# A change to a kernel

A Trainium2 kernel in raw Bass. Each change is traced through the code before it is run; then its result is given, and at the end why.

## The inputs

From the reference program:

~~~python
kernel_name = 'mk_lm_tower_d1_tok_ids768_r4_d7879d'
~~~

The reference program's inputs, by name, type and shape:

~~~text
x: int32 [8, 256]
L0_tok_emb_table: float32 [50257, 64]
L0_tok_spos0: float32 [3, 64]
L0_tok_spos1: float32 [3, 64]
L0_attn_gamma_in: float32 [192]
L0_attn_beta_in: float32 [192]
L0_attn_W_in: float32 [192, 768]
L0_attn_conv_w: float32 [384, 3]
L0_attn_conv_b: float32 [384]
L0_attn_x_proj_w: float32 [2, 384, 44]
L0_attn_dt_w: float32 [2, 12, 384]
L0_attn_dt_b: float32 [2, 384]
L0_attn_A_log: float32 [2, 384, 16]
L0_attn_D_skip: float32 [2, 384]
L0_attn_merge_w: float32 [2]
L0_attn_gamma_out: float32 [384]
L0_attn_beta_out: float32 [384]
L0_attn_W_out: float32 [384, 192]
L0_ffn_router_w: float32 [8, 192]
L0_ffn_probe_w: float32 [24, 192]
L0_ffn_router_emb: float32 [8, 24]
L0_ffn_fatigue: float32 [8]
L0_ffn_energy: float32 [8]
L0_ffn_w_fast1: float32 [8, 192, 768]
L0_ffn_w_slow1: float32 [8, 192, 768]
L0_ffn_h_fast1: float32 [8, 192, 768]
L0_ffn_m_gate1: float32 [8]
L0_ffn_b1: float32 [8, 768]
L0_ffn_w_fast2: float32 [8, 768, 192]
L0_ffn_w_slow2: float32 [8, 768, 192]
L0_ffn_h_fast2: float32 [8, 768, 192]
L0_ffn_m_gate2: float32 [8]
L0_ffn_b2: float32 [8, 192]
~~~

## The kernel

This version passes the check below. Parts that the changes do not touch are left out, as marked.

~~~python
import concourse.bass as bass
from concourse import mybir
from contextlib import ExitStack
FP32 = mybir.dt.float32
BF16 = mybir.dt.bfloat16
I32 = mybir.dt.int32
U32 = mybir.dt.uint32
ALU = mybir.AluOpType
ACT = mybir.ActivationFunctionType
AX = mybir.AxisListType
P = 128
BATCH, SEQ = 8, 256
TOK = BATCH * SEQ
TILES = TOK // P
SUB = 64
NPOS = 3
C = 192
KT, KC = 2, C // 2
DI = 384
DB = DI // P
NS = 16
RANK = 12
GT = 512
NG = TOK // GT
TG = GT // P
SG = GT // SEQ
# ... lines 27 to 33 stand in the diff
RC = E + DR + 1 + E
EPS = 1e-5
CH_CONV, CH_CB, CH_DTB, CH_ALOG, CH_D = 0, 3, 4, 6, 38
CH = 40
SHIFT = P.bit_length() - 1
# ... lines 39 to 43 left out
GATE_W = 2 * TG * DI
class Steps:
    def __init__(self, eng, sem, base=0):
        self.eng, self.sem, self.base, self.n = eng, sem, base, 0
    def __call__(self, ins):
        ins.then_inc(self.sem, 1)
# ... lines 50 to 52 left out
    def then(self, ins):
        self(ins)
        self.wait()
def build(nc, tok, emb, spos, pos, chan, w_in, gb_in, xproj, dt_w, gb_out, w_out, merge, w_route, emb_t,
          energy, fatigue, gates12, b1, b2, wf1, ws1, hf1, wf2, ws2, hf2, gates_dram, b_rows, x_rows, y_rows, out):
    ctx = ExitStack()
    with ctx:
        def sb(name, shape, dt=FP32):
            return ctx.enter_context(nc.sbuf_tensor(name, shape, dt))
        def sem(name):
            return ctx.enter_context(nc.semaphore(name))
        tok_sb = sb("tok_sb", [P, TILES], I32)
# ... lines 65 to 70 left out
        gb_in_sb = sb("gb_in_sb", [KC, KT, 2])
        merge_sb = sb("merge_sb", [P, 2])
        row_scale = sb("row_scale", [96, 1])
        w_route_sb = sb("w_route_sb", [KC, KT, RC])
# ... lines 75 to 78 left out
        b2_sb = sb("b2_sb", [E, C])
        eps_sb = sb("eps_sb", [P, 1])
        zeros = sb("zeros", [P, QN, SG])
# ... lines 82 to 86 left out
        before = sb("before", [P, P])
# ... lines 88 to 94 left out
        ln_in = sb("ln_in", [P, TILES, C])
        ln_flat = ln_in[:].rearrange("p a b -> p (a b)")
        resid = sb("resid", [P, TILES, C])
        stats = sb("stats", [P, TILES, 6])
        mv = sb("mv", [P, TILES, 2])
        rs = sb("rs", [P, TILES])
        mv2 = sb("mv2", [P, TILES, 2])
        rs2 = sb("rs2", [P, TILES])
        nt1 = sb("nt1", [P, TILES])
# ... lines 104 to 115 left out
        used = [0]
        def cut(shape, dt=FP32, parts=P):
            n = 1
            for s in shape:
                n *= s
            words = n if dt != BF16 else n // 2
            assert used[0] + words <= ARENA, used[0]
            v = arena[0:parts, used[0]:used[0] + words]
            used[0] += words
            if dt != FP32:
                v = v.bitcast(dt)
            if len(shape) == 2:
                v = v.rearrange("p (a b) -> p a b", b=shape[1])
            if len(shape) == 3:
                v = v.rearrange("p (a b c) -> p a b c", b=shape[1], c=shape[2])
            if len(shape) == 4:
                v = v.rearrange("p (a b c d) -> p a b c d", b=shape[1], c=shape[2], d=shape[3])
            return v
        u_all = [cut([DB, GT]) for _ in range(NG)]
        y_all = [m.rearrange("p a b -> p (a b)").rearrange("p (t d) -> p t d", d=DI) for m in u_all]
        temps = used[0]
        dt_all = [[cut([DB, GT]) for _ in range(2)] for _ in range(NG)]
        c_all = cut([NG, GT], BF16, parts=96)
        fronts = used[0]
        b_bc = [cut([QN, GT]) for _ in range(2)]
        decay = [cut([QN, GT]) for _ in range(DECAYS)]
        state = [cut([QN, GT]) for _ in range(STATES)]
        prod = [cut([QN, GT]) for _ in range(2)]
        dtu = [ln_flat[:, DB * GT * d:DB * GT * (d + 1)].rearrange("p (b t) -> p b t", b=DB) for d in range(2)]
        used[0] = temps
        conv = [cut([DB, GT]) for _ in range(2)]
        sz = [cut([TG, DI]) for _ in range(2)]
        gate_in = [cut([2, TG, DI]) for _ in range(2)]
        used[0] = fronts
        w_in_sb = cut([KT, 2 * DI], parts=KC)
        pos_sb = cut([2, C])
        spos_sb = cut([2, NPOS, SUB])
        w_probe = cut([C], parts=DR)
        w_x = cut([DB, P])
        dt_w_sb = cut([DI], parts=64)
        gb_out_sb = cut([2, DI])
        after_params = used[0]
        rows = cut([TILES, SUB])
        sel_d = cut([TILES, 2, NPOS])
        sel_e = cut([TILES, 2, NPOS])
        sel_w = cut([TILES, 2, NPOS])
# ... lines 162 to 176 stand in the diff
        HOT_B, HOT_A = TOP * TILES * P // 2, TOP * TILES * SLOTS
        hot_b = slot_flat[:, 0:HOT_B].bitcast(BF16).rearrange("p (a b) -> p a b", b=P)
        hot_a = slot_flat[:, HOT_B:HOT_B + HOT_A].bitcast(BF16).rearrange("p (a h b) -> p a h b", b=SLOTS, h=2)
        is_slot = slot_flat[:, HOT_B + HOT_A:HOT_B + 2 * HOT_A].rearrange("p (a b) -> p a b", b=SLOTS)
        w1_at = used[0]
        w1 = cut([E, KT, H], parts=KC + 1)
        w2_at = used[0]
        w2 = cut([E, HB, C])
        raw1 = [cut([KT, H], parts=KC) for _ in range(3)]
        raw2 = [cut([HB, C]) for _ in range(3)]
        slot_x_t = [cut([KT, P], parts=KC + 1) for _ in range(2)]
        x_cur = [cut([C]) for _ in range(2)]
        routed = cut([TILES, RC])
        w_out_sb = cut([DB, C])
        rt = {n: cut([TILES, E]) for n in ("a", "b", "logit", "top", "hot0", "hot1", "gate", "f")}
        rt_i = cut([TILES, E], U32)
        rt_sq = cut([TILES, DR])
        tables = used[0]
        rt_1 = {n: sb("rt1_" + n, [P, TILES]) for n in ("n2", "n", "m", "r", "tp", "d", "e", "s", "g0", "g1")}
        w2_flat = w2.rearrange("p a b c -> p (a b c)")
        def y_back(g):
            return w2_flat[:, TG * TOP * C * g:TG * TOP * C * (g + 1)].rearrange("p (t c) -> p t c", t=TG)
        LATE = E // 2
        used[0] = w1_at + LATE * KT * H
        gate_even, gate_odd = (cut([2, TG, DI]) for _ in range(2))
        assert used[0] <= w2_at
        used[0] = temps
        gate_back = [cut([2, TG, DI]), gate_odd, gate_even, gate_odd]
        used[0] = w2_at + LATE * HB * C
        y_t = [cut([DB, GT]) for _ in range(2)]
        x_g = [cut([TG, C]) for _ in range(2)]
        assert used[0] <= w2_at + E * HB * C
        x_g_t = [ln_flat[0:KC, KT * GT * i:KT * GT * (i + 1)].rearrange("p (k t) -> p k t", k=KT) for i in range(2)]
# ... lines 210 to 215 left out
        used[0] = tables
        B2_BANKS, B2_AT = (3, 4, 5, 6, 7, 0, 1, 2), P
        where_f, slot_f, place_f = (cut([TOP, TILES]) for _ in range(3))
        where_i, slot_i, place_i = (cut([TOP, TILES], I32) for _ in range(3))
        past = cut([SLOTS, E], parts=1)
        past_n = cut([SLOTS], parts=1)
        slot_expert = cut([SLOTS], I32, parts=1)
        cnt_i, cnt_s = (cut([E], I32) for _ in range(2))
        n_slots, end_slot, base_row = (cut([E]) for _ in range(3))
# ... lines 225 to 228 left out
        src_row = cut([SLOTS], I32)
        dst_row = cut([SLOTS], I32)
        ps = ctx.enter_context(nc.psum_tensor("ps", [P, 8, 512], FP32))
        Y, BCAST = 0, 3
        y_ps = ps[:, Y:Y + DB, :].rearrange("p a b -> p (a b)")
# ... lines 234 to 240 stand in the diff
        s_setup_v = sem("setup_vector")
        v_step = sem("vector_step")
        a_step = sem("scalar_step")
        p_step = sem("pool_step")
        s_sel_d = sem("select_logits_ready")
        s_sel_e = sem("select_exp_ready")
        s_sel_w = sem("select_weights_ready")
        s_cp = sem("row_copied")
        s_mix1 = sem("second_mix_ready")
        s_ln = sem("variance_ready")
        s_rstd = sem("rstd_ready")
        s_lnin = sem("ln_in_ready")
        s_res = sem("resid_ready")
        s_nega = sem("decay_rate_exp_ready")
        s_xn = sem("xn_ready")
        s_xn_ps = sem("xn_transposed")
        s_xn_t = sem("xn_t_ready")
        s_xi = sem("xi_ready")
        s_z = sem("z_ready")
        s_sz = sem("sz_ready")
        s_conv = sem("conv_ready")
        s_u = sem("u_ready")
# ... lines 263 to 343 left out
        FRONT_LOADS, PAR_LOADS = 2, 22
# ... lines 345 to 350 left out
        def _(sp):
            sp.dma_start(tok_sb[:], tok).then_inc(s_tok, 16)
            sp.dma_start(spos_sb.rearrange("p a b c -> p (a b c)"), spos.to_broadcast([P, 2 * NPOS * SUB])).then_inc(s_front, 16)
            sp.dma_start(pos_sb, pos).then_inc(s_front, 16)
            sp.wait_ge(s_setup_v, 1)
            loads = [(chan_sb[:], chan), (w_in_sb, w_in), (gb_in_sb[:], gb_in),
                     (dt_w_sb[0:RANK, :], dt_w[0]), (dt_w_sb[32:32 + RANK, :], dt_w[1]),
                     (merge_sb[:], merge.to_broadcast([P, 2])),
                     (gb_out_sb.rearrange("p a b -> p (a b)"), gb_out.to_broadcast([P, 2 * DI]))]
            for d in range(2):
                loads.append((row_scale[64 + NS * d:64 + NS * (d + 1), :], merge[:, d:d + 1].to_broadcast([NS, 1])))
                for at, first, n in ((32 * d, 0, RANK), (64 + NS * d, RANK, NS), (96 + NS * d, RANK + NS, NS)):
                    loads.append((w_x[:, :, at:at + n], xproj[:, d, :, first:first + n]))
            loads += [(w_route_sb[:, :, 0:E + DR], w_route), (emb_t_sb[:], emb_t[0:DR, 0:E]), (w_probe, emb_t[0:DR, E:E + C]),
                      (energy_sb[:], energy.to_broadcast([P, E])), (fatigue_sb[:], fatigue.to_broadcast([P, E])),
                      (mg_sb[:].rearrange("p a b -> p (a b)"), gates12.to_broadcast([P, 2 * E])),
                      (b2_sb[:], b2)]
            assert len(loads) == PAR_LOADS, len(loads)
            for dst, src in loads:
                sp.dma_start(dst, src).then_inc(s_par, 16)
# ... lines 371 to 383 left out
            def load_b(G, d):
                sp.dma_start(b_bc[d].rearrange("p n t -> p (n t)"),
                             b_rows[d, bass.ds(QN * G, QN), :].rearrange("(o n) t -> o (n t)", o=1).to_broadcast([P, QN * GT])).then_inc(s_b_ld[d], 16)
# ... lines 387 to 400 left out
            def load_first(e):
                for k, src in enumerate((wf1, ws1, hf1)):
                    sp.dma_start(raw1[k], src[bass.ds(e, 1), :, :, :].rearrange("e p a b -> (e p) a b")).then_inc(s_raw1, 16)
            def load_second(e):
                for k, src in enumerate((wf2, ws2, hf2)):
                    sp.dma_start(raw2[k], src[bass.ds(e, 1), :, :, :].rearrange("e p a b -> (e p) a b")).then_inc(s_raw2, 16)
# ... lines 407 to 415 left out
            for g in range(NG):
                sp.dma_start(y_back(g), y_rows[TOP * GT * g:TOP * GT * (g + 1), :].rearrange("(t p k) c -> p t (k c)", p=P, k=TOP)).then_inc(s_back[g], 16)
            for g in range(NG):
                sp.wait_ge(s_final, g + 1)
                sp.dma_start(out[GT * g:GT * (g + 1), :].rearrange("(t p) c -> p t c", p=P), resid[:, TG * g:TG * (g + 1), :]).then_inc(s_store, 16)
            sp.wait_ge(s_store, 16 * NG)
        @block.gpsimd
        def _(pool):
            g_ = nc.gpsimd
            st = Steps(pool, p_step)
# ... lines 426 to 432 stand in the diff
            g_.affine_select(out=ident[:], in_=ident[:], compare_op=ALU.not_equal, fill=1.0, base=0,
                             pattern=[[-1, P]], channel_multiplier=1).then_inc(s_ident, 1)
            for r in range(3):
                st.then(g_.affine_select(out=pick[:], in_=pick[:], compare_op=ALU.not_equal, fill=1.0, base=-32 * r,
                                         pattern=[[-1, 32]], channel_multiplier=1))
            st(g_.memset(before[:], 1.0))
            st(g_.iota(iota_i[:], pattern=[[1, E]], base=0, channel_multiplier=0))
            st(g_.iota(iota_pi[:], pattern=[[1, P]], base=0, channel_multiplier=0))
            st(g_.iota(row_ii[:], pattern=[[1, TOP], [TOP * P, TILES]], base=1, channel_multiplier=TOP))
            st(g_.iota(spare_i[:], pattern=[[P, SLOTS]], base=TOP * TOK + 1, channel_multiplier=1))
# ... lines 443 to 466 stand in the diff
                if g >= 2:
                    pool.wait_ge(s_gate_st[g % 2], 16)
                for i in range(2):
                    last = g_.tensor_tensor(gate_in[g % 2][:, i], sz[g % 2], gb_out_sb[:, i:i + 1, :].to_broadcast([P, TG, DI]), ALU.mult)
                last.then_inc(s_gate_in, 1)
            for n in range(2 * NG):
                pool.wait_ge(s_c, n + 1)
                g_.tensor_tensor(sp_pos[n % SP], sp_pos[n % SP], sp_w[n % SP], ALU.subtract).then_inc(s_rc, 1)
            pool.wait_ge(s_dt, 2 * NG)
            with pool.Fori(0, NG) as g:
                for q in range(NQ):
                    for k in range(PER_QUAD):
                        i = PER_QUAD * q + k
                        d, blk = divmod(k, DB)
# ... lines 481 to 484 left out
                        g_.tensor_tensor(state[i % STATES], dtu[d][:, blk:blk + 1, :].to_broadcast([P, QN, GT]),
                                         b_bc[d], ALU.mult).then_inc(s_in, 1)
            def combine(e):
                for raw, w, parts, row, loaded, made in ((raw1, w1, KC, 0, s_raw1, s_w1), (raw2, w2, P, 1, s_raw2, s_w2)):
                    f, s, h = (m.rearrange("p a b -> p (a b)") for m in raw)
                    n = w.shape[2] * w.shape[3]
                    flat = w.rearrange("p e a b -> p (e a b)")[0:parts]
                    pool.wait_ge(loaded, 48 * (e + 1))
                    st.then(g_.tensor_tensor(s, s, mg_sb[0:parts, row, e:e + 1].to_broadcast([parts, n]), ALU.mult))
                    st.then(g_.tensor_tensor(s, s, f, ALU.add))
                    g_.tensor_tensor(flat[:, n * e:n * (e + 1)], s, h, ALU.add).then_inc(made, 1)
            def gather(first, end):
                for s in range(first, end):
                    g_.indirect_dma_start(out=slot_rows[:, s, :], out_offset=None, in_=x_rows,
                                          in_offset=bass.IndirectOffsetOnAxis(ap=src_row[:, s:s + 1].bitcast(U32), axis=0)).then_inc(s_gather, 16)
# ... lines 500 to 512 left out
            for s in range(SLOTS):
                pool.wait_ge(s_y, s + 1)
                g_.indirect_dma_start(out=y_rows, out_offset=bass.IndirectOffsetOnAxis(ap=dst_row[:, s:s + 1].bitcast(U32), axis=0),
                                      in_=slot_rows[:, s, :], in_offset=None).then_inc(s_scatter, 16)
            pool.wait_ge(s_scatter, 16 * SLOTS)
        @block.vector
        def _(dve):
# ... lines 520 to 527 left out
            def moments(src, t0, n, m, done):
                for t in range(n):
                    st(v.bn_stats(stats[:, t0 + t, :], src(t)))
                st.wait()
                for t in range(n):
                    last = v.bn_aggr(m[:, t0 + t, :], stats[:, t0 + t, :])
                last.then_inc(done, 1)
            def newton(t0, n, m, root):
                var, r, a, b = m[:, t0:t0 + n, 1], root[:, t0:t0 + n], nt1[:, t0:t0 + n], nt2[:, t0:t0 + n]
                st.then(v.tensor_tensor(a, r, r, ALU.mult))
# ... lines 538 to 584 stand in the diff
                for t in range(TG):
                    i = g * TG + t
                    last = v.tensor_scalar(xn[g % 2][:, t, :], ln_in[:, i, :], rs2[:, i:i + 1], None, ALU.mult)
                last.then_inc(s_xn, 1)
            def constants():
# ... lines 590 to 597 left out
                st(v.tensor_copy(row_id[:], row_ii[:]))
                st(v.tensor_copy(spare[:], spare_i[:]))
                st.then(v.tensor_scalar(row_lo_i[:], row_ii[:], 63, None, ALU.bitwise_and))
                st.then(v.tensor_copy(row_lo[:], row_lo_i[:]))
                st(v.tensor_tensor(row_hi[:], row_id[:], row_lo[:], ALU.subtract))
# ... lines 603 to 620 stand in the diff
                    if g >= 2:
                        dve.wait_ge(s_u, DB * (g - 2) + blk + 1)
                    cv = conv[g % 2][:, blk, :].rearrange("p (s t) -> p s t", t=SEQ)
                    bank = ps[:, 2 + blk, :]
                    xi = bank.rearrange("p (s t) -> p s t", t=SEQ)
                    st.then(v.tensor_scalar(conv[g % 2][:, blk, :], bank, chan_sb[:, blk, 1:2], chan_sb[:, blk, CH_CB:CH_CB + 1],
                                            ALU.mult, ALU.add))
                    st.then(v.scalar_tensor_tensor(cv[:, :, 1:SEQ], xi[:, :, 0:SEQ - 1], chan_sb[:, blk, 0:1],
                                                   cv[:, :, 1:SEQ], ALU.mult, ALU.add))
# ... lines 630 to 639 stand in the diff
            def split_c(g):
                hi, mid, lo = c_parts[g % 2]
                bank = ps[96:P, 0, :]
                dve.wait_ge(s_lb_ps, g + 1)
                if g >= 2:
                    dve.wait_ge(s_stack[g % 2], 48)
                st.then(v.tensor_copy(hi, bank))
                st.then(v.tensor_tensor(c_rest, bank, hi, ALU.subtract))
                st.then(v.tensor_copy(mid, c_rest))
                v.tensor_tensor(lo, c_rest, mid, ALU.subtract).then_inc(s_split, 1)
            def correction(n):
# ... lines 651 to 653 left out
                v.scalar_tensor_tensor(w, w, -1.0, e, ALU.add, ALU.subtract).then_inc(s_c, 1)
            def dt_sum(n):
                dt = dt_all[n // 2][n % 2]
                dve.wait_ge(s_l, n + 1)
                dve.wait_ge(s_rc, n + 1)
                v.tensor_tensor(dt, sp_pos[n % SP], dt, ALU.add).then_inc(s_dt, 1)
            def times_u(g, d):
                words = DB * GT
# ... lines 662 to 667 stand in the diff
                        dve.wait_ge(s_split, n // 2)
                    split_c(n // 2)
                correction(n)
# ... lines 671 to 677 stand in the diff
                    times_u(0, 1)
            dve.sem_inc(s_mul, MUL0)
            dve.sem_inc(s_scan, PER_QUAD)
            dt_sum(2 * NG - 1)
            dve.wait_ge(s_dt, 2 * NG)
# ... lines 683 to 716 left out
            def gate_y(g):
                dve.wait_ge(s_gate_ld[g], 16)
                for t in range(TG):
                    i = TG * g + t
                    st(v.scalar_tensor_tensor(y_all[g][:, t, :], y_all[g][:, t, :], mv[:, i, 0:1], gate_back[g][:, 0, t, :],
                                              ALU.subtract, ALU.mult))
                st.wait()
                for t in range(TG):
                    i = TG * g + t
                    last = v.scalar_tensor_tensor(y_all[g][:, t, :], y_all[g][:, t, :], rs[:, i:i + 1], gate_back[g][:, 1, t, :],
                                                  ALU.mult, ALU.add)
                last.then_inc(s_yn, 1)
            def add_layer(g):
                dve.wait_ge(s_o_ps, g + 1)
                part = resid[:, TG * g:TG * (g + 1), :]
                v.tensor_tensor(part.rearrange("p (a b) c -> p a (b c)", b=2), part.rearrange("p (a b) c -> p a (b c)", b=2),
                                ps[:, 3:5, 0:2 * C], ALU.add).then_inc(s_added, 1)
                dve.wait_ge(s_added, g + 1)
                moments(lambda t: resid[:, TG * g + t, :], TG * g, TG, mv2, s_ln2)
            def norm_x(g):
                dve.wait_ge(s_rstd2, g + 1)
                newton(TG * g, TG, mv2, rs2)
# ... lines 739 to 741 left out
                for t in range(TG):
                    i = TG * g + t
                    last = v.tensor_scalar(x_g[g % 2][:, t, :], resid[:, i, :], mv2[:, i, 0:1], rs2[:, i:i + 1], ALU.subtract, ALU.mult)
# ... lines 745 to 748 left out
            v.tensor_copy(w_route_sb[:, :, E + DR + 1:RC], ps[0:KC, 7, E:(1 + KT) * E].rearrange("p (k e) -> p k e", k=KT)).then_inc(s_wr, 1)
            dve.wait_ge(s_rstd_y, 1)
            newton(0, TG * (NG - 1), mv, rs)
            gate_y(0)
            dve.wait_ge(s_yv, NG)
            moments(lambda t: y_all[NG - 1][:, t, :], TG * (NG - 1), TG, mv, s_ln_y)
            for g in range(NG):
                if g + 1 == NG - 1:
                    dve.wait_ge(s_rstd_y, 2)
                    newton(TG * (NG - 1), TG, mv, rs)
# ... lines 759 to 766 left out
            st(v.tensor_reduce(rt_1["n2"][:], rt_sq, AX.X, ALU.add))
# ... lines 768 to 773 left out
            st(v.reciprocal(rt_1["r"][:], rt_1["m"][:]))
            st(v.reciprocal(gain_1[:], gain_r[:]))
            st(v.tensor_scalar(rt_1["tp"][:], routed[:, :, E + DR], 0.02 / C, None, ALU.mult))
            st(v.tensor_scalar(gain_p[:], gain[:], 1.0, None, ALU.add))
            st(v.tensor_tensor(bias_e[:], energy_sb[:], fatigue_sb[:], ALU.subtract))
            st.wait()
            def by_tile(m):
                return m[:].unsqueeze(2).to_broadcast([P, TILES, E])
# ... lines 782 to 796 left out
            v.tensor_tensor(rt_1["d"][:], rt["top"][:, :, 1], rt["top"][:, :, 0], ALU.subtract).then_inc(s_gd, 1)
            st.wait()
            st.then(v.tensor_copy(rt["f"], rt_i))
            st(v.tensor_tensor(rt["hot0"], by_expert(iota_e), rt["f"][:, :, 0:1].to_broadcast([P, TILES, E]), ALU.is_equal))
            st(v.tensor_tensor(rt["hot1"], by_expert(iota_e), rt["f"][:, :, 1:2].to_broadcast([P, TILES, E]), ALU.is_equal))
# ... lines 802 to 805 left out
            st.then(v.reciprocal(rt_1["g0"][:], rt_1["s"][:]))
# ... lines 807 to 816 left out
            st.then(v.tensor_scalar(cnt_i, run_tot[:, :, TILES - 1], float(P - 1), None, ALU.add))
# ... lines 818 to 820 left out
            st(v.tensor_tensor(past, iota_p[0:1, 0:SLOTS].unsqueeze(2).to_broadcast([1, SLOTS, E]),
                               end_slot[0:1, :].unsqueeze(1).to_broadcast([1, SLOTS, E]), ALU.is_ge))
            st.then(v.tensor_tensor(base_row, end_slot, n_slots, ALU.subtract))
            st(v.tensor_scalar(base_row, base_row, float(P), None, ALU.mult))
            st.then(v.tensor_tensor(offs, run_tot, tot, ALU.subtract))
            st.then(v.tensor_tensor(offs, offs, base_row.unsqueeze(2).to_broadcast([P, E, TILES]), ALU.add))
# ... lines 827 to 832 left out
            for k in range(TOP):
                st(v.tensor_reduce(where_f[:, k, :], picked[k], AX.X, ALU.add))
            st.then(v.tensor_reduce(past_n, past, AX.X, ALU.add))
            st(v.tensor_scalar(slot_expert, past_n, float(E - 1), None, ALU.min))
# ... lines 837 to 841 left out
            def each(m, n):
                return m.rearrange("p k t -> p (k t)").unsqueeze(2).to_broadcast([P, TOP * TILES, n])
            st.then(v.tensor_tensor(is_slot, iota_p[:, 0:SLOTS].unsqueeze(1).to_broadcast([P, TOP * TILES, SLOTS]), each(slot_f, SLOTS), ALU.is_equal))
            for h, part in enumerate((row_hi, row_lo)):
                st(v.tensor_tensor(hot_a[:, :, h, :], is_slot, each(part[:], SLOTS), ALU.mult))
            v.tensor_tensor(hot_b, iota_p[:].unsqueeze(1).to_broadcast([P, TOP * TILES, P]), each(place_f, P), ALU.is_equal).then_inc(s_place, 1)
# ... lines 848 to 857 left out
            for i in range(2):
                last = v.memset(slot_x_t[i][KC:KC + 1, KT - 1, :], 1.0)
            last.then_inc(s_one, 1)
            for first, bank, n in ((5, 0, 3), (0, 3, 5)):
                part = resid[:, 2 * first:2 * (first + n), :].rearrange("p (a b) c -> p a (b c)", b=2)
                last = v.tensor_tensor(part, part, ps[:, bank:bank + n, B2_AT:B2_AT + 2 * C], ALU.add)
# ... lines 864 to 868 left out
            def keep(s):
                dve.wait_ge(s_o2, s + 1)
                row = slot_rows[:, bass.ds(s, 1), :].rearrange("p a c -> p (a c)") if not isinstance(s, int) else slot_rows[:, s, :]
                v.tensor_copy(row, ps[:, 3, 0:C]).then_inc(s_y, 1)
# ... lines 873 to 878 left out
            for g in range(NG):
# ... lines 880 to 882 left out
                for k in range(TOP):
                    for t in range(TG):
                        i = g * TG + t
                        last = v.scalar_tensor_tensor(resid[:, i, :], y_back(g)[:, t, C * k:C * k + C], rt_1[f"g{k}"][:, i:i + 1],
                                                      resid[:, i, :], ALU.mult, ALU.add)
# ... lines 888 to 893 left out
        def _(act):
            a = nc.scalar
            a.preload_act_table_set("natural_log_exp_and_others")
            st = Steps(act, a_step)
            def rstd(t0, n, m, root, ready, k, done):
                act.wait_ge(ready, k)
# ... lines 900 to 940 stand in the diff
                    act.wait_ge(s_b_st[g % 2], 32)
                a.activation(lb[g % 2], ps[0:96, 0, :], ACT.Copy, scale=row_scale[:]).then_inc(s_lb, 1)
            a.preload_act_table_set("natural_log_exp_and_others")
            keep_lb(0)
            for g in range(NG):
                for d in range(2):
# ... lines 947 to 949 left out
                    if n == 0:
                        act.wait_ge(s_u, NG * DB)
# ... lines 952 to 957 left out
                    for blk in range(DB):
                        act.wait_ge(s_dt_ps, DB * n + blk + 1)
                        bias = chan_sb[:, blk, CH_DTB + d:CH_DTB + d + 1]
                        bank = ps[:, DT_BANK + DB * d + blk, :]
                        st(a.activation(dt[:, blk, :], bank, ACT.Abs, bias=bias))
                        a.activation(sp_pos[n % SP][:, blk, :], bank, ACT.Relu, bias=bias).then_inc(s_pos, 1)
                    st.wait()
                    a.activation(sp_e[n % SP], dt, ACT.Exp, scale=-1.0).then_inc(s_e, 1)
# ... lines 966 to 968 left out
                    a.activation(dt, sp_e[n % SP], ACT.Ln, bias=1.0).then_inc(s_l, 1)
            def exps(k, g, G):
                d, blk = divmod(k, DB)
# ... lines 972 to 975 left out
                for n in range(QN):
                    q = G - NQ * g
                    scale = neg_a[:, blk, d, bass.ds(q * QN + n, 1)]
                    a.activation(out_b[:, n, :, lo:hi], src[:, :, lo:hi], ACT.Exp, scale=scale)
                a.activation(out_b[:, :, :, 0 if d == 0 else SEQ - 1], zeros[:], ACT.Copy).then_inc(s_decay, 1)
            def keep_y(g):
                act.wait_ge(s_sum, SUM0 + NQ * PER_QUAD * (g + 1))
                for t in range(TG):
                    last = a.activation(y_all[g][:, t, :], y_ps[:, DI * t:DI * (t + 1)], ACT.Copy, accum_out=y_sum[:, TG * g + t:TG * g + t + 1])
                last.then_inc(s_yv, 1)
            def moments_y(g):
                tiles = slice(TG * g, TG * (g + 1))
                act.wait_ge(s_yv, g + 1)
                st(a.activation(mv[:, tiles, 0], y_sum[:, tiles], ACT.Copy, scale=1.0 / DI))
                st.then(a.activation(y_neg[:, tiles], y_sum[:, tiles], ACT.Copy, scale=-1.0 / DI))
                for t in range(TG):
                    i = TG * g + t
                    st(a.activation(ps[:, 7, P:P + DI], y_all[g][:, t, :], ACT.Square, bias=y_neg[:, i:i + 1], accum_out=y_sq[:, i:i + 1]))
                    st.wait()
                a.activation(mv[:, tiles, 1], y_sq[:, tiles], ACT.Copy, scale=1.0 / DI).then_inc(s_ln_y, 1)
# ... lines 996 to 999 left out
            for g in range(NG):
# ... lines 1001 to 1006 left out
                if g == NG - 1:
                    rstd(0, TG * g, mv, rs, s_ln_y, g, s_rstd_y)
# ... lines 1009 to 1018 left out
            rstd(TG * (NG - 1), TG, mv, rs, s_ln_y, NG, s_rstd_y)
            def keep_y_t(g):
# ... lines 1021 to 1023 left out
                a.activation(y_t[g % 2], ps[:, 0:DB, :], ACT.Copy).then_inc(s_yt, 1)
# ... lines 1025 to 1027 left out
            def route(g):
                act.wait_ge(s_xg, g + 1)
                act.dma_start(x_rows[GT * g:GT * (g + 1), :].rearrange("(t p) c -> p t c", p=P), x_g[g % 2]).then_inc(s_xs[g % 2], 16)
# ... lines 1031 to 1033 left out
                a.activation(x_g_t[g % 2], ps[0:KC, 5:5 + KT, :], ACT.Copy).then_inc(s_xg_t, 1)
            def keep_routed(g):
                act.wait_ge(s_r_ps, g + 1)
                a.activation(routed[:, TG * g:TG * (g + 1), :],
                             ps[:, 7, :].rearrange("p (t c) -> p t c", t=TG)[:, :, 0:RC], ACT.Copy).then_inc(s_r, 1)
            keep_y_t(0)
            for g in range(NG):
# ... lines 1041 to 1044 left out
                rstd(TG * g, TG, mv2, rs2, s_ln2, g + 1, s_rstd2)
# ... lines 1046 to 1054 left out
            act.dma_start(w1[KC:KC + 1, :, 1, :], b1).then_inc(s_bias, 16)
# ... lines 1056 to 1060 left out
            a.activation(rt_1["e"][:], rt_1["d"][:], ACT.Exp).then_inc(s_ge, 1)
            for part in range(4):
                act.wait_ge(s_gt_ps, part + 1)
                a.activation(gate_t[:, GT * part:GT * (part + 1)], ps[0:E, 3 + part, :], ACT.Copy).then_inc(s_gt, 1)
            def copy_x(s, half):
# ... lines 1066 to 1068 left out
                a.activation(x_cur[half], slot_rows[:, bass.ds(s, 1), :].rearrange("p a c -> p (a c)"), ACT.Copy).then_inc(s_xc, 1)
            def keep_x_t(s, half):
# ... lines 1071 to 1073 left out
                a.activation(slot_x_t[half][0:KC], ps[0:KC, 2, 0:KT * P].rearrange("p (k t) -> p k t", t=P), ACT.Copy).then_inc(s_xt, 1)
# ... lines 1075 to 1095 left out
        def _(pe):
            t_ = nc.tensor
            mm = t_.matmul
            def transpose(o, src, parts, start=True):
                return mm(o, src, ident[0:parts, 0:parts], start=start, stop=True, is_transpose=True, skip_group_check=True)
            pe.wait_ge(s_ident, 1)
            pe.wait_ge(s_par, 16 * (PAR_LOADS))
            def norm_transposes(g):
                pe.wait_ge(s_xn, g + 1)
                for t in range(TG):
# ... lines 1106 to 1130 stand in the diff
                    pe.wait_ge(s_lb, g)
                    pe.wait_ge(s_split, g)
                for blk in range(DB):
                    last = mm(ps[:, 0, :], w_x[:, blk, :], u_all[g][:, blk, :], start=blk == 0, stop=blk == DB - 1)
                last.then_inc(s_lb_ps, 1)
            projections(0)
            pe.wait_ge(s_conv, NG * DB)
            pe.wait_ge(s_sz, NG * TG)
            for g in range(NG):
                pe.wait_ge(s_lb, g + 1)
                for d in range(2):
                    for blk in range(DB):
                        if g:
                            pe.wait_ge(s_pos, DB * (2 * (g - 1) + d) + blk + 1)
                        mm(ps[:, DT_BANK + DB * d + blk, :], dt_w_sb[32 * d:32 * d + RANK, P * blk:P * blk + P],
# ... lines 1146 to 1148 left out
            def c_rows(g, G, d):
                pe.wait_ge(s_mul, DB * (2 * G + d) + MUL0)
                for n in range(QN):
                    j = (G - NQ * g) * QN + n + NS * d
                    last = mm(ps[:, BCAST + n, :], pick[:, bass.ds(j, 1)].to_broadcast([96, P]), c_all[:, g, :], start=True, stop=True)
# ... lines 1154 to 1163 left out
            def skip_term(g, tiles):
                for t in tiles:
                    for blk in range(DB):
                        c = t * DB + blk
                        mm(y_ps[:, P * c:P * c + P], u_all[g][:, blk, P * t:P * t + P], skip[:, blk, :], start=False, stop=True,
# ... lines 1169 to 1188 left out
            mm(ps[:, 7, 0:E], ones[0:DR, :], emb_sq[:], start=True, stop=True)
            for k in range(KT):
                last = mm(ps[0:KC, 7, (1 + k) * E:(2 + k) * E], w_probe[:, KC * k:KC * k + KC], emb_t_sb[:], start=True, stop=True)
# ... lines 1192 to 1210 left out
            def out_product(g):
# ... lines 1212 to 1214 left out
                for t in range(TG):
                    for blk in range(DB):
                        last = mm(ps[:, 3 + t // 2, C * (t % 2):C * (t % 2) + C], y_t[g % 2][:, blk, P * t:P * t + P], w_out_sb[:, blk, :],
                                  start=blk == 0, stop=blk == DB - 1)
                last.then_inc(s_o_ps, 1)
            def route(g):
# ... lines 1221 to 1223 left out
                for t in range(TG):
                    for k in range(KT):
                        last = transpose(ps[0:KC, 5 + k, P * t:P * t + P], x_g[g % 2][:, t, KC * k:KC * k + KC], P)
# ... lines 1227 to 1230 left out
                for t in range(TG):
                    for k in range(KT):
                        last = mm(ps[:, 7, P * t:P * t + RC], x_g_t[g % 2][:, k, P * t:P * t + P], w_route_sb[:, k, :],
# ... lines 1234 to 1246 left out
            mm(ps[:, 1, 0:TILES * E], ones[:], hot_cols, start=True, stop=True).then_inc(s_cnt, 1)
# ... lines 1248 to 1374 left out
~~~

## The check

Each version is built for the chip and then run in the instruction-level simulator with its race detector on. The run must end, and the outputs must be finite and agree with the reference within bounds. A version can fail by a data race, a semaphore race, a deadlock, NaN or inf, wrong values, a read of memory that it has not written, or a refusal by the build. The simulator fills memory that was never written with NaN and refuses most reads of bytes that still belong to an earlier tile.

## Change 1, to the kernel above

~~~diff
--- before.py
+++ after.py
@@ -27,7 +27,6 @@
 NQ, QN = 4, 4
 E, H = 8, 768
 HB = H // P
-HT = TILES // 2
 STATES, DECAYS = 4, 3
 SP = 3
 DR = 24
@@ -162,15 +161,15 @@
         sel_m = cut([TILES, 2])
         sel_s = cut([TILES, 2])
         sel_r = cut([TILES, 2])
-        mix = [cut([HT, SUB]) for _ in range(2)]
+        mix = [cut([TG, SUB]) for _ in range(2)]
         used[0] = after_params
         lb = [cut([GT], parts=96) for _ in range(2)]
         c_rest = cut([GT])[96:P]
         c_parts = [[cut([GT], BF16)[96:P] for _ in range(3)] for _ in range(2)]
         sp_pos, sp_e, sp_w = zip(*[[cut([DB, GT]) for _ in range(3)] for _ in range(SP)])
-        used[0] -= 3 * DB * GT
+        used[0] -= 2 * TG * C + NG * KT * GT
         xn = [cut([TG, C]) for _ in range(2)]
-        xn_t = [cut([KT, GT], parts=KC) for _ in range(2)]
+        xn_t = [cut([KT, GT], parts=KC) for _ in range(NG)]
         used[0] = 0
         slot_rows = cut([SLOTS, C])
         slot_flat = slot_rows.rearrange("p a b -> p (a b)")
@@ -234,7 +233,7 @@
         s_tok = sem("tokens_loaded")
         s_front = sem("front_loaded")
         s_par = sem("params_loaded")
-        s_rows = [sem("rows_gathered_0"), sem("rows_gathered_1")]
+        s_rows = [sem(f"rows_gathered_{i}") for i in range(NG)]
         s_ln_in = sem("layer_norm_variance_ready")
         s_rstd_in = sem("layer_norm_rstd_ready")
         s_ident = sem("ident_ready")
@@ -426,7 +425,7 @@
             pool.wait_ge(s_tok, 16)
             for t in range(TILES):
                 g_.indirect_dma_start(out=rows[:, t, :], out_offset=None, in_=emb,
-                                      in_offset=bass.IndirectOffsetOnAxis(ap=tok_sb[:, t:t + 1].bitcast(U32), axis=0)).then_inc(s_rows[t // HT], 16)
+                                      in_offset=bass.IndirectOffsetOnAxis(ap=tok_sb[:, t:t + 1].bitcast(U32), axis=0)).then_inc(s_rows[t // TG], 16)
             st(g_.memset(ident[:], 0.0))
             st(g_.memset(pick[:], 0.0))
             st.wait()
@@ -443,24 +442,26 @@
             st.wait()
             g_.affine_select(out=before[:], in_=before[:], compare_op=ALU.is_ge, fill=0.0, base=-1,
                              pattern=[[1, P]], channel_multiplier=-1).then_inc(s_ident, 1)
-            pool.wait_ge(s_sel_w, 2)
             pool.wait_ge(s_front, 16 * FRONT_LOADS)
-            half = slice(HT, TILES)
-            dst = ln_in[:, half, 2 * SUB:3 * SUB]
-            for k in range(NPOS):
-                o = dst if k == 0 else mix[1]
-                st.then(g_.tensor_tensor(o, spos_sb[:, 1:2, k, :].to_broadcast([P, HT, SUB]),
-                                         sel_w[:, half, 1, k:k + 1].to_broadcast([P, HT, SUB]), ALU.mult))
-                if k:
-                    ins = g_.tensor_tensor(dst, dst, mix[1], ALU.add)
-                    if k == NPOS - 1:
-                        ins.then_inc(s_mix1, 1)
-                    else:
-                        st.then(ins)
-            for h in range(2):
-                half = slice(HT * h, HT * (h + 1))
-                pool.wait_ge(s_lnin, h + 1)
-                g_.tensor_tensor(resid[:, half, :], resid[:, half, :], ln_in[:, half, :], ALU.add).then_inc(s_res, 1)
+            for g in range(1, NG):
+                pool.wait_ge(s_sel_w, g + 1)
+                part = slice(TG * g, TG * (g + 1))
+                dst = ln_in[:, part, 2 * SUB:3 * SUB]
+                for k in range(NPOS):
+                    o = dst if k == 0 else mix[1]
+                    st.then(g_.tensor_tensor(o, spos_sb[:, 1:2, k, :].to_broadcast([P, TG, SUB]),
+                                             sel_w[:, part, 1, k:k + 1].to_broadcast([P, TG, SUB]), ALU.mult))
+                    if k:
+                        ins = g_.tensor_tensor(dst, dst, mix[1], ALU.add)
+                        if k == NPOS - 1:
+                            ins.then_inc(s_mix1, 1)
+                            pool.wait_ge(s_mix1, g)
+                        else:
+                            st.then(ins)
+            for g in range(NG):
+                part = slice(TG * g, TG * (g + 1))
+                pool.wait_ge(s_lnin, g + 1)
+                g_.tensor_tensor(resid[:, part, :], resid[:, part, :], ln_in[:, part, :], ALU.add).then_inc(s_res, 1)
             pool.wait_ge(s_par, 16 * PAR_LOADS)
             for g in range(NG):
                 pool.wait_ge(s_sz, TG * (g + 1))
@@ -538,47 +539,47 @@
                 st.then(v.scalar_tensor_tensor(b, var, EPS, a, ALU.add, ALU.mult))
                 st.then(v.tensor_scalar(a, b, -0.5, 1.5, ALU.mult, ALU.add))
                 st.then(v.tensor_tensor(r, r, a, ALU.mult))
-            def select(h):
-                half = slice(HT * h, HT * (h + 1))
-                dve.wait_ge(s_rows[h], 16 * HT)
-                six = rows[:, half, 0:2 * NPOS].rearrange("p t (i k) -> p t i k", k=NPOS)
-                st.then(v.tensor_reduce(sel_m[:, half], six, AX.X, ALU.max))
-                v.tensor_tensor(sel_d[:, half], six, sel_m[:, half].unsqueeze(3).to_broadcast([P, HT, 2, NPOS]), ALU.subtract).then_inc(s_sel_d, 1)
-                dve.wait_ge(s_sel_e, h + 1)
-                st.then(v.tensor_reduce(sel_s[:, half], sel_e[:, half], AX.X, ALU.add))
-                st.then(v.reciprocal(sel_r[:, half], sel_s[:, half]))
-                v.tensor_tensor(sel_w[:, half], sel_e[:, half], sel_r[:, half].unsqueeze(3).to_broadcast([P, HT, 2, NPOS]), ALU.mult).then_inc(s_sel_w, 1)
-                dve.wait_ge(s_sel_w, h + 1)
+            def select(g):
+                part = slice(TG * g, TG * (g + 1))
+                dve.wait_ge(s_rows[g], 16 * TG)
+                six = rows[:, part, 0:2 * NPOS].rearrange("p t (i k) -> p t i k", k=NPOS)
+                st.then(v.tensor_reduce(sel_m[:, part], six, AX.X, ALU.max))
+                v.tensor_tensor(sel_d[:, part], six, sel_m[:, part].unsqueeze(3).to_broadcast([P, TG, 2, NPOS]), ALU.subtract).then_inc(s_sel_d, 1)
+                dve.wait_ge(s_sel_e, g + 1)
+                st.then(v.tensor_reduce(sel_s[:, part], sel_e[:, part], AX.X, ALU.add))
+                st.then(v.reciprocal(sel_r[:, part], sel_s[:, part]))
+                v.tensor_tensor(sel_w[:, part], sel_e[:, part], sel_r[:, part].unsqueeze(3).to_broadcast([P, TG, 2, NPOS]), ALU.mult).then_inc(s_sel_w, 1)
+                dve.wait_ge(s_sel_w, g + 1)
                 dve.wait_ge(s_front, 16 * FRONT_LOADS)
-            def mix_in(h, i):
-                half = slice(HT * h, HT * (h + 1))
-                dst = ln_in[:, half, SUB * (i + 1):SUB * (i + 2)]
+            def mix_in(g, i):
+                part = slice(TG * g, TG * (g + 1))
+                dst = ln_in[:, part, SUB * (i + 1):SUB * (i + 2)]
                 for k in range(NPOS):
                     o = dst if k == 0 else mix[0]
-                    st.then(v.tensor_tensor(o, spos_sb[:, i:i + 1, k, :].to_broadcast([P, HT, SUB]),
-                                            sel_w[:, half, i, k:k + 1].to_broadcast([P, HT, SUB]), ALU.mult))
+                    st.then(v.tensor_tensor(o, spos_sb[:, i:i + 1, k, :].to_broadcast([P, TG, SUB]),
+                                            sel_w[:, part, i, k:k + 1].to_broadcast([P, TG, SUB]), ALU.mult))
                     if k:
                         st.then(v.tensor_tensor(dst, dst, mix[0], ALU.add))
-            def embed(h):
-                half = slice(HT * h, HT * (h + 1))
-                dve.wait_ge(s_cp, h + 1)
+            def embed(g):
+                part = slice(TG * g, TG * (g + 1))
+                dve.wait_ge(s_cp, g + 1)
                 st.then(v.scalar_tensor_tensor(
-                    resid[:, half, :].rearrange("p (b t) c -> p b (t c)", t=2), ln_in[:, half, :].rearrange("p (b t) c -> p b (t c)", t=2),
-                    float(C) ** 0.5, pos_sb.rearrange("p t c -> p (t c)").unsqueeze(1).to_broadcast([P, BATCH // 2, 2 * C]),
+                    resid[:, part, :].rearrange("p (b t) c -> p b (t c)", t=2), ln_in[:, part, :].rearrange("p (b t) c -> p b (t c)", t=2),
+                    float(C) ** 0.5, pos_sb.rearrange("p t c -> p (t c)").unsqueeze(1).to_broadcast([P, SG, 2 * C]),
                     ALU.mult, ALU.add))
-                moments(lambda t: resid[:, HT * h + t, :], HT * h, HT, mv, s_ln)
-            def norm_twice(h):
-                half = slice(HT * h, HT * (h + 1))
-                dve.wait_ge(s_rstd, h + 1)
-                newton(HT * h, HT, mv, rs)
-                st.then(v.tensor_tensor(nt1[:, half], rs[:, half], rs[:, half], ALU.mult))
-                v.tensor_tensor(mv2[:, half, 1], mv[:, half, 1], nt1[:, half], ALU.mult).then_inc(s_ln_in, 1)
-                for t in range(HT * h, HT * (h + 1)):
+                moments(lambda t: resid[:, TG * g + t, :], TG * g, TG, mv, s_ln)
+            def norm_twice(g):
+                part = slice(TG * g, TG * (g + 1))
+                dve.wait_ge(s_rstd, g + 1)
+                newton(TG * g, TG, mv, rs)
+                st.then(v.tensor_tensor(nt1[:, part], rs[:, part], rs[:, part], ALU.mult))
+                v.tensor_tensor(mv2[:, part, 1], mv[:, part, 1], nt1[:, part], ALU.mult).then_inc(s_ln_in, 1)
+                for t in range(TG * g, TG * (g + 1)):
                     last = v.tensor_scalar(ln_in[:, t, :], resid[:, t, :], mv[:, t, 0:1], rs[:, t:t + 1], ALU.subtract, ALU.mult)
                 last.then_inc(s_lnin, 1)
-                dve.wait_ge(s_lnin, h + 1)
-                dve.wait_ge(s_rstd_in, h + 1)
-                newton(HT * h, HT, mv2, rs2)
+                dve.wait_ge(s_lnin, g + 1)
+                dve.wait_ge(s_rstd_in, g + 1)
+                newton(TG * g, TG, mv2, rs2)
             def norm_in(g):
                 if g >= 2:
                     dve.wait_ge(s_xn_ps, g - 1)
@@ -603,18 +604,16 @@
                 for blk in range(DB):
                     last = v.tensor_scalar(skip[:, blk, :], ident[:], d_merged[:, blk:blk + 1], None, ALU.mult)
                 last.then_inc(s_skip, 1)
-            select(0)
-            mix_in(0, 0)
-            mix_in(0, 1)
-            embed(0)
-            norm_twice(0)
-            norm_in(0)
-            norm_in(1)
-            select(1)
-            mix_in(1, 0)
-            dve.wait_ge(s_mix1, 1)
-            embed(1)
-            dve.wait_ge(s_par, 16 * PAR_LOADS)
+            def begin(g):
+                select(g)
+                mix_in(g, 0)
+                if g == 0:
+                    mix_in(g, 1)
+                else:
+                    dve.wait_ge(s_mix1, g)
+                embed(g)
+                norm_twice(g)
+                norm_in(g)
             def convolve(g):
                 for blk in range(DB):
                     dve.wait_ge(s_xi, DB * g + blk + 1)
@@ -630,10 +629,13 @@
                     v.scalar_tensor_tensor(cv[:, :, 0:SEQ - 1], xi[:, :, 1:SEQ], chan_sb[:, blk, 2:3],
                                            cv[:, :, 0:SEQ - 1], ALU.mult, ALU.add).then_inc(s_conv, 1)
             norm_twice(1)
+            begin(0)
+            begin(1)
+            begin(2)
+            dve.wait_ge(s_par, 16 * PAR_LOADS)
             convolve(0)
-            norm_in(2)
+            begin(3)
             convolve(1)
-            norm_in(3)
             constants()
             convolve(2)
             convolve(3)
@@ -662,6 +664,7 @@
                 dt = arena[:, bass.ds(g * (2 * words) + (temps + d * words), words)]
                 u = arena[:, bass.ds(g * words, words)]
                 v.tensor_tensor(dtu[d].rearrange("p b t -> p (b t)"), dt, u, ALU.mult).then_inc(s_x, 1)
+            dve.wait_ge(s_xn_ps, NG)
             for n in range(2 * NG):
                 if n % 2 == 0:
                     if n:
@@ -671,7 +674,7 @@
                 if n:
                     dt_sum(n - 1)
                 if n == 4:
-                    dve.wait_ge(s_res, 2)
+                    dve.wait_ge(s_res, NG)
                     dve.wait_ge(s_xn_ps, NG)
                     dve.wait_ge(s_dt, n)
                     times_u(0, 0)
@@ -900,41 +903,52 @@
                 st.then(a.activation(nt2[:, t0:t0 + n], m[:, t0:t0 + n, 1], ACT.Ln, bias=eps_sb[:]))
                 a.activation(root[:, t0:t0 + n], nt2[:, t0:t0 + n], ACT.Exp, scale=-0.5).then_inc(done, 1)
             act.wait_ge(s_setup_v, 1)
-            def select_exp(h):
-                half = slice(HT * h, HT * (h + 1))
-                act.wait_ge(s_sel_d, h + 1)
-                a.activation(sel_e[:, half], sel_d[:, half], ACT.Exp).then_inc(s_sel_e, 1)
-                a.activation(ln_in[:, half, 0:SUB], rows[:, half], ACT.Copy).then_inc(s_cp, 1)
-            def norm_roots(h):
-                rstd(HT * h, HT, mv, rs, s_ln, h + 1, s_rstd)
-                rstd(HT * h, HT, mv2, rs2, s_ln_in, h + 1, s_rstd_in)
+            def select_exp(g):
+                part = slice(TG * g, TG * (g + 1))
+                act.wait_ge(s_sel_d, g + 1)
+                a.activation(sel_e[:, part], sel_d[:, part], ACT.Exp).then_inc(s_sel_e, 1)
+                a.activation(ln_in[:, part, 0:SUB], rows[:, part], ACT.Copy).then_inc(s_cp, 1)
+            def norm_roots(g):
+                rstd(TG * g, TG, mv, rs, s_ln, g + 1, s_rstd)
+                rstd(TG * g, TG, mv2, rs2, s_ln_in, g + 1, s_rstd_in)
+            def keep_xn_t(g):
+                act.wait_ge(s_xn_ps, g + 1)
+                for k in range(KT):
+                    a.activation(xn_t[g][:, k, :], ps[0:KC, k, :], ACT.Identity, scale=gb_in_sb[:, k, 0:1],
+                                 bias=gb_in_sb[:, k, 1:2]).then_inc(s_xn_t, 1)
             select_exp(0)
             norm_roots(0)
-            act.wait_ge(s_par, 16 * (PAR_LOADS))
+            select_exp(1)
+            act.wait_ge(s_par, 16 * PAR_LOADS)
+            keep_xn_t(0)
+            norm_roots(1)
+            select_exp(2)
+            keep_xn_t(1)
+            norm_roots(2)
+            select_exp(3)
+            norm_roots(3)
             a.activation(neg_a[:], chan_sb[:, :, CH_ALOG:CH_ALOG + 2 * NS].rearrange("p b (d n) -> p b d n", n=NS), ACT.Exp).then_inc(s_nega, 1)
-            def keep_xn_t(g):
-                act.wait_ge(s_xn_ps, g + 1)
-                if g >= 2:
-                    act.wait_ge(s_z, TG * (g - 1))
-                for k in range(KT):
-                    a.activation(xn_t[g % 2][:, k, :], ps[0:KC, k, :], ACT.Identity, scale=gb_in_sb[:, k, 0:1],
-                                 bias=gb_in_sb[:, k, 1:2]).then_inc(s_xn_t, 1)
-            select_exp(1)
-            keep_xn_t(0)
-            keep_xn_t(1)
-            norm_roots(1)
-            for g in range(NG):
-                if 0 < g < NG - 1:
-                    keep_xn_t(g + 1)
+            keep_xn_t(2)
+            def silu_u(g):
+                for blk in range(DB):
+                    act.wait_ge(s_conv, DB * g + blk + 1)
+                    a.activation(u_all[g][:, blk, :], conv[g % 2][:, blk, :], ACT.Silu).then_inc(s_u, 1)
+            def silu_z(g):
                 if g >= 2:
                     act.wait_ge(s_gate_in, g - 1)
                 for t in range(TG):
                     n = TG * g + t
                     act.wait_ge(s_z, n + 1)
                     a.activation(sz[g % 2][:, t, :], ps[:, 5 + n % 3, 0:DI], ACT.Silu).then_inc(s_sz, 1)
-                for blk in range(DB):
-                    act.wait_ge(s_conv, DB * g + blk + 1)
-                    a.activation(u_all[g][:, blk, :], conv[g % 2][:, blk, :], ACT.Silu).then_inc(s_u, 1)
+            silu_u(0)
+            keep_xn_t(3)
+            silu_u(1)
+            silu_u(2)
+            silu_z(0)
+            silu_u(3)
+            silu_z(1)
+            silu_z(2)
+            silu_z(3)
             def keep_lb(g):
                 act.wait_ge(s_lb_ps, g + 1)
                 if g >= 2:
@@ -1106,25 +1120,22 @@
                     for k in range(KT):
                         last = transpose(ps[0:KC, k, P * t:P * t + P], xn[g % 2][:, t, KC * k:KC * k + KC], P)
                 last.then_inc(s_xn_ps, 1)
-            norm_transposes(0)
-            for g in range(NG):
-                x = xn_t[g % 2]
+            for g in range(NG):
+                norm_transposes(g)
                 pe.wait_ge(s_xn_t, KT * (g + 1))
                 for blk in range(DB):
                     if g:
                         pe.wait_ge(s_conv, DB * (g - 1) + blk + 1)
                     for k in range(KT):
-                        last = mm(ps[:, 2 + blk, :], w_in_sb[:, k, P * blk:P * blk + P], x[:, k, :], start=k == 0, stop=k == KT - 1)
+                        last = mm(ps[:, 2 + blk, :], w_in_sb[:, k, P * blk:P * blk + P], xn_t[g][:, k, :], start=k == 0, stop=k == KT - 1)
                     last.then_inc(s_xi, 1)
-                if g + 1 < NG:
-                    norm_transposes(g + 1)
-                for t in range(TG):
-                    n = TG * g + t
-                    if n >= 3:
-                        pe.wait_ge(s_sz, n - 2)
-                    for k in range(KT):
-                        last = mm(ps[:, 5 + n % 3, 0:DI], x[:, k, P * t:P * t + P], w_in_sb[:, k, DI:2 * DI], start=k == 0, stop=k == KT - 1)
-                    last.then_inc(s_z, 1)
+            for n in range(TILES):
+                g, t = divmod(n, TG)
+                if n >= 3:
+                    pe.wait_ge(s_sz, n - 2)
+                for k in range(KT):
+                    last = mm(ps[:, 5 + n % 3, 0:DI], xn_t[g][:, k, P * t:P * t + P], w_in_sb[:, k, DI:2 * DI], start=k == 0, stop=k == KT - 1)
+                last.then_inc(s_z, 1)
             def projections(g):
                 pe.wait_ge(s_u, DB * (g + 1))
                 if g:
~~~

### Trace

1. The hunks in order.
- Constants: `HT` goes; sizes come from `TG` = 4.
- Arena: `mix` shrinks to `[TG, SUB]`; the step back becomes `2 * TG * C + NG * KT * GT`; `xn_t` has NG = 4 buffers.
- `s_rows` becomes four semaphores, indexed on Pool by `t // TG`.
- Pool: the second position mix runs per group 1..3 with `s_mix1`; the residual add runs per group with `s_lnin` and `s_res`.
- Vector: `select`, `mix_in`, `embed`, `norm_twice` take a group.
- Vector order: `begin(g)` is defined, calls to it are added, old calls are removed, and `norm_twice(1)` stays as context.
- Vector later: a wait on `s_xn_ps` before the correction loop; `s_res` to NG.
- Scalar: per-group roots, `keep_xn_t` reordered, Silu split into `silu_u` and `silu_z`.
- Tensor: all transposes and x products first, all z products after.

2. Arena space. The old step back was 3·3·512 = 4608 words, then `xn` took 2·4·192 = 1536 and `xn_t` 2·1024 = 2048, ending 1024 words below the end of the `sp_*` cuts. The new step back is 1536 + 4·2·512 = 5632, and the cuts then take 1536 + 4096 = 5632, ending exactly at the old high mark that the `sp_*` cuts had already reached. `assert used[0] + words <= ARENA` holds. Whether a left-out line still names `HT` cannot be seen; every printed use is replaced.

3. Do the larger `xn_t` buffers meet `sp_*` writers too early? The three slots of `SP` take 3·4608 = 13824 words; the last 5632 words reach 1024 words back into slot 1, i.e. its `sp_w`. The last readers of `xn_t` are the z products. Scalar writes `sp_*` after `silu_z(3)`, which waits for `s_z` up to 16, so those reads are finished. Vector writes `sp_w` in `correction`, after the Scalar's `s_e`. No overlap in time.

4. Gather counts. Pool increments `s_rows[t // TG]` four times by 16 for each group, and `select(g)` waits for `16 * TG` = 64 on its own semaphore. All four completions are needed for 64, so partial completions cannot satisfy it.

5. Pool mix. For g = 1, `pool.wait_ge(s_sel_w, 2)`; the k = 2 add increments `s_mix1` to 1 and Pool waits for it before `mix[1]` is rewritten. For g = 3 the value is 3, and Vector's `begin(3)` waits for `s_mix1` 3. The writes go to columns 128..191 of `ln_in`; Scalar's copy goes to 0..63 and Vector's `mix_in(g, 0)` to 64..127. Disjoint columns. The residual adds come after, at `s_lnin` 1..4; they do not gate the `begin` calls, because `norm_in` reads `ln_in` and not `resid`.

6. Vector's order of execution. The lines between `def convolve(g)` and `constants()` at the outer indent after the change are:
`norm_twice(1)`, `begin(0)`, `begin(1)`, `begin(2)`, `dve.wait_ge(s_par, 16 * PAR_LOADS)`, `convolve(0)`, `begin(3)`, `convolve(1)`.
Is `norm_twice(1)` a removed line? It carries no minus sign in the hunk. The hunk header agrees: ten old lines are two continuation lines, `norm_twice(1)`, `convolve(0)`, `norm_in(2)`, `convolve(1)`, `norm_in(3)`, `constants()`, `convolve(2)`, `convolve(3)`. So the call stays, and its indent puts it outside `convolve`.

7. What ran before it in the old order? `select(0)` through `embed(1)` preceded it, so `s_ln` had reached 2. Those calls are all deleted in the preceding hunk and are replaced by `begin`, whose first call now comes after `norm_twice(1)`. The only body left between is definitions.

8. Run `norm_twice(1)`. Its first instruction is `dve.wait_ge(s_rstd, g + 1)`, so `s_rstd` must reach 2. `s_rstd` is incremented by Scalar in `rstd(TG * g, TG, mv, rs, s_ln, g + 1, s_rstd)`, once per group, after `act.wait_ge(ready, k)`. For the first increment `s_ln` must be 1. `s_ln` is incremented only by `moments(..., mv, s_ln)` inside `embed(g)`, which is on Vector behind the blocked wait.

9. Does Scalar reach even that point? It begins with `select_exp(0)`, waiting `s_sel_d` 1. `s_sel_d` is incremented in Vector's `select(0)`, also behind the blocked wait. Scalar stops at `s_sel_d` = 0.

10. The other engines. Pool finishes its gathers and constants and stops at `s_sel_w` 2, which comes from Vector's `select`. Tensor passes `s_ident` and `s_par` and stops in `norm_transposes(0)` at `s_xn` 1, from Vector's `norm_in(0)`. SP's parameter loads need only `s_setup_v`, set earlier by Vector. Nothing in these queues can raise `s_rstd`. Could a left-out line raise it? Left-out Vector lines 520 to 527 precede even the definition of `moments`, so none of them can have advanced the embed chain through it.

11. The remaining reorderings, briefly. Scalar needs `s_sel_d` 2 before `keep_xn_t(0)`; `begin(1)` gives it without depending on `keep_xn_t(0)`. `begin(2)` calls `norm_in(2)`, which waits `s_xn_ps` 1, met by Tensor's first transposes. Tensor's `norm_transposes(1)` rewrites banks 0 and 1 after `s_xn_t` 2, so Scalar's reads are done. z bank reuse is held by `s_sz, n - 2`. These close, yet none of them is reached at run time.

12. Weighing. The space and operand shapes build: `[P, SG, 2 * C]` with SG = 2 matches four tiles in pairs. No race is evident among the few instructions that run before the stall, gathers, loads and Pool constants among them. The leftover `norm_twice(1)` ahead of `begin(0)` waits for a value that depends on Vector instructions after it, on every schedule. The forecast is a deadlock, with Vector held at `s_rstd` >= 2 while that semaphore stays 0.

Verdict before the run: it deadlocks (chance of passing: 2 in 100).

### Result

The version deadlocked.

~~~text
DeadlockException: Deadlock detected!
simulate(): machine quiescent with 63 timeline(s) still parked — deadlock:
  core 0 I-2225: parked on SemWait { wait: SyncWait { sync_type: semaphore, id: 114, ant_name: Some("select_logits_ready"), wait_mode: sem_ge_imm, wait_value: Some(1), wait_reg: None }, receive_overhead_ns: 8 }
  core 0 I-293: parked on SemWait { wait: SyncWait { sync_type: semaphore, id: 116, ant_name: Some("select_weights_ready"), wait_mode: sem_ge_imm, wait_value: Some(2), wait_reg: None }, receive_overhead_ns: 35 }
[cut]
~~~

## Trying a fix

Steps 6 to 10 found it. The message's "select_logits_ready" at 1 is Scalar in `select_exp(0)`; "select_weights_ready" at 2 is Pool before its group 1 mix. Both need Vector's `select`, behind the leftover `norm_twice(1)`. The message is cut before any line for `s_rstd`.

~~~diff
--- before.py
+++ after.py
@@ -629,5 +629,4 @@
                     v.scalar_tensor_tensor(cv[:, :, 0:SEQ - 1], xi[:, :, 1:SEQ], chan_sb[:, blk, 2:3],
                                            cv[:, :, 0:SEQ - 1], ALU.mult, ALU.add).then_inc(s_conv, 1)
-            norm_twice(1)
             begin(0)
             begin(1)
~~~

`begin(1)` already calls `norm_twice(1)` after its own `embed(1)`, so dropping the stray call lets `select(0)` run and loses no work. The remaining order closes: `begin(3)` needs `s_xn_ps` 2, which comes from Tensor's `norm_transposes(1)` after `begin(1)`, and `keep_xn_t(2)` follows `norm_roots(3)`, which `begin(3)` feeds. The risk is what the stall hid: the four `xn_t` buffers over `sp_*`, and left-out waits. The printed waits order those reuses. Chance of passing: 88 in 100.

The patched version passed the check.

The run confirms that removing the call ends the deadlock; the patched version was not run on a chip. The patch cures the fault and gives up nothing: the per-group order, the four `xn_t` buffers and all waits outside the stray call stay. One forecast sentence says too much: "The printed waits order those reuses." For Vector's write of `sp_w` in `correction`, the lines before the write are left out.

## Why change 1 failed

The deciding rule comes from the code: an engine's queue cannot pass a wait whose increments depend on later instructions of that queue. In the old order `embed(0)` and `embed(1)` stood ahead of the call, so the same wait was satisfiable.

A chip would hang too (not run); the Trainium skill's page "Debugging Trainium Hangs" lists an unsatisfiable set of semaphore waits as a cause of hangs.

The trace in hindsight. The forecast of the trace was right. Steps 6 to 8 decided it, and they hold. Recounted: 10 old lines in that hunk, 5632 words stepped back and 5632 cut, 64 per gather semaphore.

Two remarks rested on left-out lines: step 3's "after the Scalar's `s_e`" for `correction`, and step 10's "set earlier by Vector" for `s_setup_v`. Neither carries the finding.

The patched version keeps the `xn_t` layout, the `s_rows` counts and the new Tensor and Scalar order, and it passed, so for the simulator those doubts of steps 2 to 5 and 11 are settled.

To carry over. When a sequence of calls is regrouped into a per-group function, check each call left as unmarked context at its new place: the waits inside it must be met by increments that do not depend on later instructions of the same engine.
